# A change to a kernel

A Trainium2 kernel in raw Bass. Each change is traced through the code before it is run; then its result is given, and at the end why.

## The inputs

The reference program's inputs, by name, type and shape:

~~~text
x: float32 [2, 256, 64, 64]
L0_conv_w_qkv: float32 [768, 256]
L0_conv_w_proj: float32 [256, 256]
L1_conv_g_w: float32 [256, 256]
L1_conv_g_b: float32 [256]
L1_conv_theta_w: float32 [64, 64]
L1_conv_theta_b: float32 [64]
L1_conv_phi_w: float32 [64, 192]
L1_conv_phi_b: float32 [64]
L1_conv_W_w: float32 [256, 256]
L1_conv_W_b: float32 [256]
L1_conv_bn_gamma: float32 [256]
L1_conv_bn_beta: float32 [256]
L1_conv_bn_mean: float32 [256]
L1_conv_bn_var: float32 [256]
~~~

## The kernel

This version passes the check below. Parts that the changes do not touch are left out, as marked.

~~~python
from collections import namedtuple
from contextlib import ExitStack
import concourse.bass as bass
from concourse import mybir
ALU = mybir.AluOpType
ACT = mybir.ActivationFunctionType
AX = mybir.AxisListType
F32 = mybir.dt.float32
F16 = mybir.dt.float16
BF16 = mybir.dt.bfloat16
I32 = mybir.dt.int32
B, C, H, W = 2, 256, 64, 64
N = H * W
CT = C // 128
HEADS, D = 8, 32
G = 4
NG = HEADS // G
CH = 512
NC = N // CH
JT = N // 128
CM = C // 4
M = N // 4
MT = M // 128
LP = G * CH // 128
# ... lines 25 to 33 left out
SCORE = 1.0 / (QS * QS * float(D) ** 0.5)
GROUP = 3
RING = 36
SUM_D = [2, 6, 9, 13, 16, 20, 23, 27]
SUM_V = [j for j in range(JT) if j not in SUM_D]
ADDS = len(SUM_V) - 1
UNITS = NC * JT * G
GROUPS = -(-UNITS // GROUP)
def group_size(k):
    return min(GROUP, UNITS - k * GROUP)
def exps_through(c, j):
# ... lines 45 to 51 stand in the diff
    first = exps_through(0, JT - 1) + SUMS_A
    start = first - (first * GROUP / 2 - BEHIND) / rate
    done, at = [], 0
    for k in range(GROUPS):
        ready = 2 * (min((k + 1) * GROUP, UNITS) // G)
        share = int(rate * (k + 1 - start)) - 2 * sum(1 for n in SUM_STEPS if n <= k)
        to = ready if k == GROUPS - 1 else min(ready, share)
        to -= to % (2 * JT) in (1, 2 * JT - 1)
        at = max(at, to)
# ... lines 61 to 69 stand in the diff
FIRST = 3
SIDES_AT = [[] for _ in range(JT)]
for _s in range(FIRST, len(SIDES)):
    SIDES_AT[(_s - FIRST) * (JT - 1) // (len(SIDES) - FIRST)].append(_s)
assert SUM_V[:2] == [0, 1] and RING % GROUP == 0 and RING % G == 0
Part = namedtuple("Part", "tensor tensor_end scalar vector vector_end gpsimd sync sems signals")
KB = 1024
def conv_seq(nc, x, wqkv, wproj, gw, tw, pw, ww, vectors, biases, out, r_dram, r1_dram):
    x_v = x.rearrange("b (t p) n -> b p t n", p=128)
    out_v = out.rearrange("b (t p) n -> b p t n", p=128)
    with ExitStack() as root:
# ... lines 81 to 84 left out
        def sb(ctx, name, shape, dt=F32):
            return ctx.enter_context(nc.sbuf_tensor(unique(name), shape, dt))
        def sem(ctx, name):
            return ctx.enter_context(nc.semaphore(unique(name)))
        scores6 = root.enter_context(nc.psum_tensor("scores6", [128, 6 * CH], F32))
        bank = [scores6[:, i * 3 * CH:(i + 1) * 3 * CH] for i in range(2)]
        psOL = root.enter_context(nc.psum_tensor("psOL", [128, 2 * CH], F32))
# ... lines 92 to 101 left out
        spread = sb(root, "spread", [64, 128])
# ... lines 103 to 106 left out
        L = sb(root, "L", [128, CH])
        Ls = sb(root, "Ls", [128, NG, NC, LP])
        bound = sb(root, "bound", [128, 4])
        arena = sb(root, "arena", [128, 162 * KB // 4])
        def view(at, shape, dt=F32):
            size = 4 if dt == F32 else 2
            flat = arena[:, at // 4:(at + size * shape[0] * shape[1] * shape[2]) // 4]
            flat = flat if dt == F32 else flat.bitcast(dt)
            return flat.rearrange("p (a b c) -> p a b c", b=shape[1], c=shape[2])
        RING_AT = 56 * KB
        SUMS_AT = RING_AT + 2 * KB * RING
        LAST_AT = 56 * KB
        SECOND_AT = 72 * KB
        LATE = 104 * KB
        SPLIT_AT = [120 * KB, 136 * KB, 144 * KB, 152 * KB]
        OUT_AT = 24 * KB
        KS = view(0, (1, G, N), F16)[:, 0]
        QS2 = [view(32 * KB + 4 * KB * k, (1, G, CH), F16)[:, 0] for k in range(2)]
        V = view(40 * KB, (1, JT, G * D))[:, 0]
# ... lines 126 to 134 left out
        Ost = view(SUMS_AT + 32 * KB, (1, 1, CH))[:, 0, 0]
        wp_sb = view(SUMS_AT, (1, CT, C))[:, 0]
        OUT_OF = [2, 0, 1, 3, 4, 5, 6, 7]
        O = [view(OUT_AT + 4 * KB * OUT_OF[c], (1, NG, CH))[:, 0] for c in range(NC)]
# ... lines 139 to 141 left out
        o_dram = nc.dram_tensor("att_out", (NG, 128, N), F32, kind="Internal").ap()
# ... lines 143 to 164 left out
        def load_x(sp, b, c):
            cs = slice(c * CH, (c + 1) * CH)
# ... lines 167 to 252 left out
        def projection(g):
# ... lines 254 to 268 left out
            def tensor(pe, between):
                def unit(c, k):
# ... lines 271 to 274 left out
                    for n, (wp, xp) in enumerate(((0, Xh), (1, Xh), (0, Xl))):
# ... lines 276 to 281 left out
                        for t in range(CT):
                            last = nc.tensor.matmul(slot(w), wq[wp][:, t, outs], xp[:, t, c * CH:(c + 1) * CH],
                                                    start=(n == 0 and t == 0), stop=(n == 2 and t == CT - 1))
                    last.then_inc(s_mm, 1)
                def value_unit(c):
                    if c >= 2:
                        pe.wait_ge(s_ve, c - 1)
                    for r in range(4):
                        js = slice((4 * c + r) * 128, (4 * c + r + 1) * 128)
                        for t in range(CT):
                            for n, (xp, wp) in enumerate(((Xh, 0), (Xh, 1), (Xl, 0))):
                                last = nc.tensor.matmul(
# ... lines 294 to 303 left out
            def scalar(act, loaded, room, q_free):
                def high(c):
                    cs = slice(c * CH, (c + 1) * CH)
# ... lines 307 to 330 left out
            def vector(dve, between):
# ... lines 332 to 336 left out
                def low(c):
                    cs = slice(c * CH, (c + 1) * CH)
# ... lines 339 to 353 left out
                last = staged[(NC - 1) % 2][:, :, 0, :]
# ... lines 355 to 364 left out
            def sync(sp):
                for c in range(NC + 1):
                    if c < NC:
                        sp.wait_ge(s_ev, c + 1)
                        sp.dma_start(qk_dram[:, :, c * CH:(c + 1) * CH].rearrange("k p n -> p k n"),
                                     staged[c % 2].rearrange("p a b n -> p (a b) n")).then_inc(s_st[c % 2], 16)
                    if c:
                        d = c - 1
                        ds = slice(d * CH, (d + 1) * CH)
                        sp.wait_ge(s_st[d % 2], 16 * (d // 2 + 1))
# ... lines 375 to 377 left out
            sems = [s_mm, s_ev, s_hi, s_xh, s_xl, s_sq, s_nx, s_vm, s_ve] + s_st + s_k
            signals = dict(ev=s_ev, ve=s_ve, nx=s_nx, st=s_st, k=s_k, stacked=stacked, queries=stack_queries)
            return Part(tensor, None, scalar, vector, None, None, sync, sems, signals)
        def attention(g, ready_for, ahead):
            s_ev, s_ve, s_nx, s_st, s_k = (ready_for.signals[n] for n in ("ev", "ve", "nx", "st", "k"))
            stacked, stack_queries = ready_for.signals["stacked"], ready_for.signals["queries"]
            s_dma = [sem(root, f"s_dma{k}_{g}") for k in range(2)]
            s_ready = sem(root, f"s_ready_{g}")
            s_exp = sem(root, f"s_exp_{g}")
            s_pv = sem(root, f"s_pv_{g}")
            s_add = sem(root, f"s_add_{g}")
            s_sum = sem(root, f"s_sum_{g}")
            s_o_free = sem(root, f"s_o_free_{g}")
            s_l_free = sem(root, f"s_l_free_{g}")
            s_out = sem(root, f"s_out_{g}")
            s_inv = sem(root, f"s_inv_{g}")
            s_r = sem(root, f"s_ri_{g}")
            s_b = sem(root, f"s_b_{g}")
# ... lines 396 to 401 stand in the diff
            def sums_in(c):
                return (psO, psL)[c % 2] if c < NC - 1 else psO
            def adds_by(c):
                return (c + 1) * ADDS - (c == NC - 1)
            def sums_of_acc(pe, c):
                if c < NC - 1:
                    pe.wait_ge(s_o_free, c + 1)
                else:
                    pe.wait_ge(s_l_free, c)
                    r = (NC * JT - 1) * G % RING
                    for h in range(G):
                        nc.tensor.matmul(sums_in(c)[h * D:(h + 1) * D, :], ones[:], P[:, r + h, :],
                                         start=True, stop=False)
                pe.wait_ge(s_add, adds_by(c))
                for h in range(G):
                    last = nc.tensor.matmul(sums_in(c)[h * D:(h + 1) * D, :], ones[:], acc[c % 2][:, h, :],
                                            start=(c < NC - 1), stop=False)
                last.then_inc(s_sum, 1)
            def sums_of_dma(pe, c):
                for k in range(2):
                    pe.wait_ge(s_dma[k], 16 * len(SUM_D) * (c + 1))
                for h in range(G):
                    last = nc.tensor.matmul(sums_in(c)[h * D:(h + 1) * D, :], ones[:], accD[c % 2][:, h, :],
                                            start=False, stop=True)
                last.then_inc(s_sum, 1)
            def tensor(pe, free):
                def scores(k):
                    for i in range(group_size(k)):
# ... lines 430 to 437 left out
                        for m in range(4):
                            last = nc.tensor.matmul(bank[k % 2][m * D:(m + 1) * D, i * CH:(i + 1) * CH],
# ... lines 440 to 442 left out
                def values(n, lo, hi):
# ... lines 444 to 449 left out
                    for h in range(G):
                        last = nc.tensor.matmul(both(c)[h * D:(h + 1) * D, lo:hi], V[:, j, h * D:(h + 1) * D],
# ... lines 452 to 491 left out
            def slot_free(act, m):
# ... lines 493 to 497 left out
                else:
                    act.wait_ge(s_add, c * ADDS + adds_through(j))
# ... lines 500 to 502 left out
            def scalar(act):
                for k in range(GROUPS):
                    u, size = k * GROUP, group_size(k)
                    act.wait_ge(s_ready, k + 1)
                    if u == 30:
                        for k2 in range(2):
                            act.wait_ge(s_st[k2], 16 * NC // 2)
                    for m in range(u, u + size):
                        if m % G == 0 and m >= RING:
                            slot_free(act, (m - RING) // G)
                    nc.scalar.activation(P[:, u % RING:u % RING + size, :],
                                         bank[k % 2][:, 0:size * CH].rearrange("p (u n) -> p u n", n=CH),
                                         ACT.Exp, scale=SCORE).then_inc(s_exp, 1)
            def output_out(dve, c):
                dve.wait_ge(s_pv, (c + 1) * JT)
                if c:
                    dve.wait_ge(s_ost, 16 * c)
                elif ahead:
                    dve.wait_ge(ahead.signals["ost"], 16 * NC)
                nc.vector.tensor_copy(Ost, both(c)).then_inc(s_o_free, 1)
# ... lines 523 to 529 stand in the diff
            def vector(dve, at, room):
                dve.wait_ge(s_tr, 1)
                nc.vector.tensor_reduce(bound[:, 0:1], guard, AX.X, ALU.max).then_inc(s_b, 1)
                dve.wait_ge(s_b, 1)
                nc.vector.tensor_tensor(bound[:, 2:3], bound[:, 0:1], bound[:, 0:1], ALU.mult).then_inc(s_b, 1)
                dve.wait_ge(s_tr, 2)
                nc.vector.tensor_reduce(worst[:, at:at + 1], guard[0:1, 0:128], AX.X, ALU.max).then_inc(s_b, 1)
                if room:
                    dve.wait_ge(*room)
                for c in range(NC):
# ... lines 540 to 546 stand in the diff
                            output_out(dve, c)
                            continue
                        dve.wait_ge(s_exp, exps_through(c, j))
                        r = (c * JT + j) * G % RING
                        new = acc[c % 2]
                        if n == 0:
                            r0 = (c * JT + SUM_V[0]) * G % RING
                            old = P[:, r0:r0 + G, :]
                        else:
# ... lines 556 to 562 stand in the diff
                sums_out(dve, NC - 1)
            def gpsimd(pool, clean):
                for c in range(NC):
                    if c == 2 and clean:
                        pool.wait_ge(s_out, 16)
                        clean(pool)
                    for i, j in enumerate(SUM_D):
                        for k in range(2):
                            r = (c * JT + j) * G % RING + 2 * k
                            src = P[:, r:r + 2, :].rearrange("p h n -> p (h n)")
                            dst = accD[c % 2][:, 2 * k:2 * k + 2, :].rearrange("p h n -> p (h n)")
                            pool.wait_ge(s_exp, exps_through(c, j))
                            if i == 0:
                                if c:
                                    pool.wait_ge(s_dma[k], 16 * len(SUM_D) * c)
                                if c >= 2:
                                    pool.wait_ge(s_sum, (c - 1) * 2)
                                elif ahead:
                                    pool.wait_ge(ahead.signals["sum"], (NC - 1 + c) * 2)
                                nc.gpsimd.dma_start(dst, src).then_inc(s_dma[k], 16)
# ... lines 583 to 618 stand in the diff
            Ph = [view(SPLIT_AT[p], (1, MT, CH), F16)[:, 0] for p in range(2)]
            Pl = [view(SPLIT_AT[2 + p], (1, MT, CH), F16)[:, 0] for p in range(2)]
            P32 = view(OUT_AT, (2, MT, CH))
            junk = view(SECOND_AT, (1, 2, M))[:, 0]
# ... lines 623 to 634 left out
            TA = view(LATE, (1, 1, N), F16)[:, 0, 0]
            TB = view(LATE + 8 * KB, (1, 1, N), F16)[:, 0, 0]
            PA = view(18 * KB, (1, 1, M), F16)[:, 0, 0]
            PB = view(20 * KB, (1, 1, M), F16)[:, 0, 0]
            GTh = view(LAST_AT, (1, MT, C), F16)[:, 0]
# ... lines 640 to 652 stand in the diff
            s_mm = sem(root, "s_mm1")
            s_ev = sem(root, "s_ev1")
            s_yh = sem(root, "s_yh")
            s_yl = sem(root, "s_yl")
# ... lines 657 to 675 left out
            s_tr = sem(root, "s_tr")
# ... lines 677 to 679 left out
            s_s = sem(root, "s_s1")
            s_e = sem(root, "s_e1")
            s_h = sem(root, "s_h1")
            s_l = sem(root, "s_l1")
            s_y = sem(root, "s_y")
            s_yf = sem(root, "s_yf")
            s_res = sem(root, "s_res")
            s_st = sem(root, "s_st1")
            q = CH // 4
# ... lines 689 to 701 stand in the diff
                if b is not None:
                    pool.wait_ge(behind.signals["sum"], NC * 2)
                nc.gpsimd.memset(TB[CM:128, :].bitcast(F32), 0.0).then_inc(s_pad, 1)
# ... lines 705 to 707 left out
                for i in range(JT):
                    pool.wait_ge(s_mx, i + 1)
                    nc.gpsimd.tensor_scalar(m16[:, i:i + 1], mx[:, i:i + 1], -SCORE1, None, ALU.mult
# ... lines 711 to 713 left out
                if clean:
                    pool.wait_ge(s_e0, JT)
                    pool.wait_ge(s_r1, 32)
                    pool.wait_ge(s_row, 32)
                    pool.wait_ge(s_s, 1)
# ... lines 719 to 739 stand in the diff
                        pe.wait_ge(s_ev, u - 3)
                    for k in range(CT):
                        last = nc.tensor.matmul(slot(u % 4), wp_sb[:, k, t * 128:(t + 1) * 128],
                                                O[c][:, k, :], start=(k == 0), stop=(k == CT - 1))
                    last.then_inc(s_mm, 1)
                def theta_phi(c):
# ... lines 746 to 751 left out
                    for n, (w, y) in enumerate(terms):
                        last = nc.tensor.matmul(slot(4 + c % 2), w, y, start=(n == 0), stop=(n == len(terms) - 1))
                    last.then_inc(s_tp, 1)
                def side(s):
                    kind, x, k = SIDES[s]
# ... lines 757 to 763 stand in the diff
                                 for w, y in ((cw[0], Yh), (cw[1], Yh), (cw[0], Yl))]
                        pe.wait_ge(s_yl, CT * x + CT)
                        for n, (w, y) in enumerate(terms):
                            last = nc.tensor.matmul(side_bank(s), w, y, start=(n == 0), stop=(n == len(terms) - 1))
                    elif kind == "gt":
                        pe.wait_ge(s_gp, CT * x + CT)
                        for t in range(CT):
                            last = nc.tensor.matmul(side_bank(s)[:, 0:C], Gp[:, t, x * 128:(x + 1) * 128],
                                                    ww_sb[:, t, :], start=(t == 0), stop=(t == CT - 1))
                    else:
                        pe.wait_ge(s_mb, HALF)
                        last = nc.tensor.transpose(side_bank(s)[0:HALF, 0:128], stat[:, 0, 0:HALF], ident[:, :])
                    last.then_inc(s_side, 1)
                if b == 0:
                    pe.wait_ge(s_sp, SPREAD)
# ... lines 779 to 794 stand in the diff
                theta_phi(NC - 1)
                side(1)
                side(2)
# ... lines 798 to 801 left out
                for i in range(JT):
# ... lines 803 to 816 left out
                    for k in range(M // CH):
                        ks = slice(k * CH, (k + 1) * CH)
                        nc.tensor.matmul(two_banks(i)[:, ks], TA[:, its], PA[:, ks], start=True, stop=False)
                        last = nc.tensor.matmul(two_banks(i)[:, ks], TB[:, its], PB[:, ks],
                                                start=False, stop=True)
                    last.then_inc(s_s0, 1)
                def scores(c, p, k):
                    o = NE * p + k
                    for r in range(SZ[k]):
                        m = slice((3 * k + r) * 128, (3 * k + r + 1) * 128)
                        dst = bank[o % 2][:, r * CH:(r + 1) * CH]
                        nc.tensor.matmul(dst, PA[:, m], TA[:, bass.ds(c * CH, CH)], start=True, stop=False)
                        last = nc.tensor.matmul(dst, PB[:, m], TB[:, bass.ds(c * CH, CH)],
                                                start=False, stop=True)
                    last.then_inc(s_s, 1)
                def output(c, p, t):
# ... lines 833 to 835 left out
                    for k in range(NE):
                        pe.wait_ge(s_l, (c + 2) * NE + k + 1)
                        for m in range(3 * k, 3 * k + SZ[k]):
                            for w, v in ((GTh, Ph), (GTl, Ph), (GTh, Pl)):
                                last = nc.tensor.matmul(psOL[:, t * CH:(t + 1) * CH], w[:, m, ts],
# ... lines 841 to 870 left out
            def scalar(act, b):
# ... lines 872 to 882 left out
                def theta_high(c):
                    act.wait_ge(s_th, c + 1)
                    for rows in (TA, TB):
                        nc.scalar.activation(rows[0:CM, c * CH:(c + 1) * CH], th[:, c % 2, :], ACT.Copy,
# ... lines 887 to 891 left out
                def phi_high(k):
                    ks = slice(k * M // 2, (k + 1) * M // 2)
                    act.wait_ge(s_ph, (k + 1) * NC // 2)
                    for rows in (slice(0, CM), slice(CM, 128)):
                        nc.scalar.activation(PA[rows, ks], ph[:, ks], ACT.Copy, scale=QS).then_inc(s_pa, 1)
                if b == 0:
                    scalar_deviation(act)
                for c in range(NC + 1):
                    if c:
                        high(CT * c - 1)
                    if c >= 2:
                        theta(c - 2)
                        theta_high(c - 2)
# ... lines 905 to 913 left out
                def exp_of(i):
# ... lines 915 to 917 left out
                    nc.scalar.activation(junk[:, i % 2, :], two_banks(i), ACT.Exp, bias=stat[:, 0, i:i + 1],
# ... lines 919 to 929 left out
                def exps(c, p):
                    for k in range(NE):
                        o = NE * p + k
                        ms = slice(3 * k, 3 * k + SZ[k])
                        act.wait_ge(s_s, c * NE + k + 1)
                        act.wait_ge(s_l, c * NE + k + 1)
                        nc.scalar.activation(
                            P32[:, p, ms, :],
                            bank[o % 2][:, 0:SZ[k] * CH].rearrange("p (u n) -> p u n", n=CH),
                            ACT.Exp, scale=SCORE1).then_inc(s_e, 1)
                        act.wait_ge(s_e, c * NE + k + 1)
                        if k == 0:
                            act.wait_ge(s_y, c * 2 + 2)
                        nc.scalar.activation(Ph[p][:, ms, :], P32[:, p, ms, :], ACT.Copy, scale=PS
                                             ).then_inc(s_h, 1)
# ... lines 945 to 947 left out
            def results(dve, c):
                ns = bass.ds(c * CH, CH)
                for t in range(CT):
                    dve.wait_ge(s_y, c * 2 + t + 5)
                    nc.vector.scalar_tensor_tensor(
                        out=z[:, t, :], in0=psOL[:, t * CH:(t + 1) * CH], scalar=sA[:, t, 3:4],
                        in1=R1[:, ns], op0=ALU.mult, op1=ALU.mult).then_inc(s_yf, 1)
                    dve.wait_ge(s_yf, c * 2 + t + 3)
                    dve.wait_ge(s_st, c * 32 + 16 * (t + 1))
                    nc.vector.scalar_tensor_tensor(
# ... lines 958 to 973 stand in the diff
                    dve.wait_ge(s_mm, u + 1)
                    nc.vector.tensor_tensor(X[:, t, cs], X[:, t, cs], slot(u % 4), ALU.add).then_inc(s_ev, 1)
                def low(u):
                    c, t = divmod(u, CT)
                    cs = slice(c * CH, (c + 1) * CH)
                    dve.wait_ge(s_yh, u + 1)
                    nc.vector.scalar_tensor_tensor(out=Yl[t][:, cs], in0=X[:, t, cs], scalar=QS,
                                                   in1=Yh[t][:, cs], op0=ALU.mult, op1=ALU.subtract
                                                   ).then_inc(s_yl, 1)
                def largest(dst, src):
                    return nc.vector.tensor_reduce(
                        dst.rearrange("p (a b) -> p a b", b=W // 2),
# ... lines 986 to 991 left out
                def phi_low(k):
                    ks = slice(k * M // 2, (k + 1) * M // 2)
                    dve.wait_ge(s_pa, 2 * k + 1)
                    nc.vector.scalar_tensor_tensor(out=PB[0:CM, ks], in0=ph[:, ks], scalar=QS, in1=PA[0:CM, ks],
                                                   op0=ALU.mult, op1=ALU.subtract).then_inc(s_pb, 1)
                def theta_low(c):
                    cs = slice(c * CH, (c + 1) * CH)
# ... lines 999 to 1002 left out
                def side_out(s):
# ... lines 1004 to 1009 left out
                    elif kind == "gt":
                        dve.wait_ge(s_gh, x + 1)
                        nc.vector.scalar_tensor_tensor(out=GTl[:, x, :], in0=side_bank(s)[:, 0:C], scalar=QS,
                                                       in1=GTh[:, x, :], op0=ALU.mult, op1=ALU.subtract
# ... lines 1014 to 1016 left out
                def values_of(s):
                    kind, x, k = SIDES[s]
                    if kind == "g":
                        dve.wait_ge(s_free, s + 1)
                        nc.vector.tensor_scalar(Gp[:, k, x * q:(x + 1) * q], pooled[:, s % 2, :], YS,
                                                col[:, k, 0:1], ALU.mult, ALU.add).then_inc(s_gp, 1)
                dve.sem_inc(s_l, 2 * NE)
# ... lines 1024 to 1034 stand in the diff
                    if c >= 2:
# ... lines 1036 to 1043 stand in the diff
                        residual(CT * c)
                    if c >= 2:
                        theta_low(c - 2)
                    if c - 2 == NC // 2 - 1:
                        phi_low(0)
                    if c < NC:
                        residual(CT * c + 1)
# ... lines 1051 to 1068 left out
                dve.wait_ge(s_tr, 1)
                nc.vector.tensor_copy(m16T[:, 1, :], psL[0:HALF, 0:128]).then_inc(s_t, 1)
                dve.wait_ge(s_tr, 2)
                nc.vector.tensor_copy(sumT[:], psO[0:JT, 0:128]).then_inc(s_t, 1)
                def lows(c, p):
                    for k in range(NE):
                        ms = slice(3 * k, 3 * k + SZ[k])
                        dve.wait_ge(s_h, c * NE + k + 1)
                        nc.vector.scalar_tensor_tensor(
                            out=Pl[p][:, ms, :], in0=P32[:, p, ms, :], scalar=PS, in1=Ph[p][:, ms, :],
                            op0=ALU.mult, op1=ALU.subtract).then_inc(s_l, 1)
# ... lines 1080 to 1085 left out
                with dve.Fori(0, NC // 2 - 1) as i:
                    lows(2 * i + 2, 0)
                    results(dve, 2 * i + 1)
                    lows(2 * i + 3, 1)
# ... lines 1090 to 1109 stand in the diff
                sp.wait_ge(s_oin[(NC - 1) % 4], 16)
                output_in(sp, NC - 1)
                sp.wait_ge(s_rec, 1)
# ... lines 1113 to 1122 stand in the diff
                sp.dma_start(TB[CM:CM + 1, 0:N // 2], m16T[:, 0, :]).then_inc(s_row, 16)
                sp.wait_ge(s_t, 1)
                sp.dma_start(TB[CM:CM + 1, N // 2:N], m16T[:, 1, :]).then_inc(s_row, 16)
                sp.wait_ge(s_t, 2)
                sp.dma_start(r1_dram[dram, 0:1, :].rearrange("a (i n) -> (a i) n", n=128), sumT).then_inc(s_r1, 16)
                sp.wait_ge(s_r1, 16)
                sp.dma_start(R1, r1_dram[dram, 0:1, :].broadcast_to([128, N])).then_inc(s_r1, 16)
                sp.wait_ge(s_row, 32)
                for c in range(NC):
                    for t in range(CT):
                        sp.wait_ge(s_res, c * 2 + t + 1)
                        sp.dma_start(out_v[dram, :, t, c * CH:(c + 1) * CH], res[:, t, :]).then_inc(s_st, 16)
                    if following is not None:
                        load_x(sp, following, c)
# ... lines 1137 to 1159 stand in the diff
        attend = []
        for g in range(NG):
            attend.append(attention(g, project[g], attend[-1] if attend else None))
        layer1 = second_layer(attend[-1], [a.signals["out"] for a in attend])
        first_sems = [s for p in project + attend for s in p.sems]
# ... lines 1165 to 1168 left out
        def clean_second(pool):
            for s in layer1.sems:
# ... lines 1171 to 1173 left out
        with nc.Block() as block:
# ... lines 1175 to 1208 left out
            def _(dve):
# ... lines 1210 to 1225 left out
                nc.vector.tensor_reduce(worst[:, B * NG:B * NG + 1], worst[:, 0:B * NG], AX.X, ALU.max).then_inc(s_bn, 1)
                dve.wait_ge(s_bn, 8)
                nc.vector.tensor_scalar(safe[:], worst[:, B * NG:B * NG + 1], (LIMIT / SCORE) ** 2, None, ALU.is_le
# ... lines 1229 to 1231 left out
            def _(pool):
                gpsimd_setup(pool)
                for b in range(B):
                    attend[0].gpsimd(pool, clean_second if b else None)
                    attend[1].gpsimd(pool, None)
                    layer1.gpsimd(pool, b, clean_first if b + 1 < B else None)
            @block.sync
            def _(sp):
                sync_setup(sp)
                for b in range(B):
# ... lines 1242 to 1245 left out
                    attend[0].sync(sp, b)
                    if b:
                        sp.wait_ge(s_clean, CLEAN * b)
# ... lines 1249 to 1255 stand in the diff
        O_all = view(SUMS_AT, (1, NG, N))[:, 0]
        def general(b):
            with ExitStack():
                for g in range(NG):
                    with nc.Block() as block:
# ... lines 1261 to 1270 left out
                        def _(sp):
# ... lines 1272 to 1275 left out
                            for c in (NC - 2, NC - 1):
                                sp.wait_ge(project[g].signals["k"][c % 2], project[g].signals["stacked"](c))
                    end_phase(project[g].sems + s_x)
                    with ExitStack() as c2:
# ... lines 1280 to 1287 left out
                        s_st = sem(c2, "s_gst")
                        s_set = sem(c2, "s_gset")
                        s_s = sem(c2, "s_gs")
# ... lines 1291 to 1295 left out
                        for h in range(G):
                            rows = slice(h * D, (h + 1) * D)
                            with nc.Block() as block:
# ... lines 1299 to 1318 left out
                                def _(pe):
                                    pe.wait_ge(s_set, 2)
                                    pe.wait_ge(s_st, 16 * 5)
                                    with pe.Fori(0, JT) as it:
                                        for k in range(2):
                                            pe.wait_ge(s_m, it * 2 + k + 1)
                                            for c in range(4):
                                                last = nc.tensor.matmul(
# ... lines 1327 to 1442 left out
~~~

## The check

Each version is built for the chip and then run in the instruction-level simulator with its race detector on. The run must end, and the outputs must be finite and agree with the reference within bounds. A version can fail by a data race, a semaphore race, a deadlock, NaN or inf, wrong values, a read of memory that it has not written, or a refusal by the build. The simulator fills memory that was never written with NaN and refuses most reads of bytes that still belong to an earlier tile.

## Change 1, to the kernel above

~~~diff
--- before.py
+++ after.py
@@ -45,7 +45,7 @@
     return ((c * JT + j) * G + G - 1) // GROUP + 1
 def adds_through(j):
     return max(1, sum(1 for t in SUM_V if t <= j) - 1)
-SUMS_A, SUMS_D, BEHIND = 8, 20, 2
+SUMS_A, SUMS_D, BEHIND = 8, 14, 2
 SUM_STEPS = sorted(exps_through(c, JT - 1) + d for c in range(NC - 1) for d in (SUMS_A, SUMS_D))
 def halves_by_step():
     rate = (2 * JT + 4) * GROUP / (G * JT)
@@ -61,9 +61,6 @@
         done.append(at)
     return done
 HALVES = halves_by_step()
-BY_DMA = [3, 4, 5, 6]
-BY_PE = [c for c in range(NC) if c not in BY_DMA]
-BUFFERS = range(4)
 SIDES = [("g", c, k) for c in range(NC) for k in range(CT)] + [("gt", m, 0) for m in range(MT)]
 SIDES.insert(16, ("turn", 0, 0))
 TURNED = SIDES.index(("turn", 0, 0))
@@ -396,6 +393,8 @@
             s_tr = sem(root, f"s_tr0_{g}")
             s_q = [sem(root, f"s_q{k}_{g}") for k in range(2)]
             s_ost = sem(root, f"s_ost_{g}")
+            s_spread = sem(root, f"s_spread_{g}")
+            s_even = sem(root, f"s_even_{g}")
             guard = psL
             def both(c):
                 return (psO, psL)[c % 2]
@@ -523,7 +522,7 @@
             def sums_out(dve, c):
                 dve.wait_ge(s_sum, (c + 1) * 2)
                 if c:
-                    dve.wait_ge(s_out, 16 * c)
+                    dve.wait_ge(s_even, c)
                 elif ahead:
                     dve.wait_ge(ahead.signals["out"], 16 * NC)
                 nc.vector.tensor_copy(L[:], sums_in(c)).then_inc(s_l_free, 1)
@@ -540,7 +539,7 @@
                     for n in range(ADDS):
                         if n == 1 and c:
                             output_out(dve, c - 1)
-                        if n == 12 and c:
+                        if n == 9 and c:
                             sums_out(dve, c - 1)
                         j = SUM_V[n + 1]
                         if c == NC - 1 and j == JT - 1:
@@ -556,7 +555,7 @@
                             dve.wait_ge(s_add, c * ADDS + n)
                             old = new
                         nc.vector.tensor_tensor(new, old, P[:, r:r + G, :], ALU.add).then_inc(s_add, 1)
-                        if n == 16 and c:
+                        if n == 13 and c:
                             dve.wait_ge(s_out, 16 * c)
                             nc.vector.reciprocal(Ls[:, g, c - 1:c, :], Ls[:, g, c - 1:c, :]).then_inc(s_inv, 1)
             def vector_end(dve):
@@ -583,36 +582,45 @@
                             else:
                                 pool.wait_ge(s_dma[k], 16 * (c * len(SUM_D) + i))
                                 nc.gpsimd.dma_start(dst, src, accum_op=ALU.add).then_inc(s_dma[k], 16)
+                        if c and i == len(SUM_D) - 2:
+                            pool.wait_ge(s_o_free, c)
+                            pool.wait_ge(s_spread, 16 * G * c)
+                            nc.gpsimd.tensor_tensor(Ost, Ost, L[:], ALU.mult).then_inc(s_even, 1)
                 for k in range(2):
                     pool.wait_ge(s_dma[k], 16 * NC * len(SUM_D))
                 pool.dma_reset(range(s_dma[0].num, s_dma[1].num + 1))
             def sync(sp, b, early=None, following=None):
                 for c in range(NC):
                     cs = slice(c * CH, (c + 1) * CH)
-                    if c == NC - 1:
-                        sp.wait_ge(s_r, 16 * (NC - 1))
-                    if c == NC - 1 and early:
-                        sp.wait_ge(s_ready, exps_through(NC - 2, JT - 1))
-                        early(sp)
+                    last = c == NC - 1
+                    if last and following:
                         sp.wait_ge(s_ready, GROUPS)
                         following(sp)
                     if c + 2 < NC:
                         sp.wait_ge(s_ready, exps_through(c, JT - 1))
                         stack_queries(sp, c + 2, s_q[c % 2])
-                    sp.wait_ge(s_o_free, c + 1)
-                    sp.dma_start(o_dram[g, :, cs], Ost).then_inc(s_ost, 16)
+                    if last:
+                        sp.wait_ge(s_o_free, NC)
+                        sp.dma_start(o_dram[g, :, cs], Ost).then_inc(s_ost, 16)
                     sp.wait_ge(s_l_free, c + 1)
                     sp.dma_start(Ls[:, g, c:c + 1, :], L[0:128:D, :]).then_inc(s_out, 16)
-                    if c < NC - 1:
+                    if not last:
                         sp.wait_ge(s_inv, c + 1)
                         sp.dma_start(r_dram[b, g * G:(g + 1) * G, cs], Ls[:, g, c:c + 1, :]
                                      ).then_inc(s_r, 16)
-            sems = [s_ready, s_exp, s_pv, s_add, s_sum, s_o_free, s_l_free, s_out, s_inv, s_r, s_b, s_tr, s_ost] + s_dma + s_q
+                        sp.wait_ge(s_r, 16 * (c + 1))
+                        for h in range(G):
+                            sp.dma_start(L[h * D:(h + 1) * D, :], r_dram[b, g * G + h:g * G + h + 1, cs]
+                                         .broadcast_to([D, CH])).then_inc(s_spread, 16)
+                        if c == NC - 2 and early:
+                            early(sp)
+                        sp.wait_ge(s_even, c + 1)
+                        sp.dma_start(o_dram[g, :, cs], Ost).then_inc(s_ost, 16)
+            sems = [s_ready, s_exp, s_pv, s_add, s_sum, s_o_free, s_l_free, s_out, s_inv, s_r, s_b, s_tr, s_ost, s_spread, s_even] + s_dma + s_q
             signals = dict(out=s_out, sum=s_sum, ready=s_ready, exp=s_exp, l_free=s_l_free, r=s_r, room=room, ost=s_ost)
             return Part(tensor, tensor_end, scalar, vector, vector_end, gpsimd, sync, sems, signals)
         def second_layer(behind, homes):
             R1 = view(0, (1, 1, N))[:, 0, 0]
-            Rr = [view(SUMS_AT + 2 * KB * (1 + c), (1, 1, CH))[0:64, 0, 0] for c in range(3)]
             Rr_last = view(16 * KB, (1, 1, CH))[0:64, 0, 0]
             Yh = [view(SPLIT_AT[t], (1, 1, N), F16)[:, 0, 0] for t in range(CT)]
             Yl = [view(SPLIT_AT[CT + t], (1, 1, N), F16)[:, 0, 0] for t in range(CT)]
@@ -640,13 +648,11 @@
             GTl = view(LAST_AT + 4 * KB, (1, MT, C), F16)[:, 0]
             z = view(LAST_AT + 8 * KB, (1, 2, CH))[:, 0]
             res = view(LAST_AT + 12 * KB, (1, 2, CH))[:, 0]
-            Rb = [junk[:, k, :].rearrange("p (g n) -> p g n", n=CH) for k in range(2)] + [z, res]
             s_ww = sem(root, "s_ww")
             s_back = sem(root, "s_back")
             s_rec = sem(root, "s_rec")
-            s_rc = [sem(root, f"s_rc{k}") for k in range(3)]
+            s_rc = sem(root, "s_rc")
             s_bc = sem(root, "s_bc")
-            s_rb = [sem(root, f"s_rb{k}") for k in BUFFERS]
             s_norm = sem(root, "s_norm")
             s_wp = sem(root, "s_wp")
             s_oin = [sem(root, f"s_oin{k}") for k in range(4)]
@@ -689,13 +695,9 @@
             SZ = [3, 3, 2]
             NE = len(SZ)
             HALF = JT // 2
-            def rows_of(c):
-                return 0 if c == 0 else 2 if c == NC - 1 else 1
             def two_banks(i):
                 k = (i + 1) % 3
                 return scores6[:, k * 2 * CH:(k + 1) * 2 * CH]
-            def spread_to(c):
-                return psOL if c else scores6[:, 4 * CH:6 * CH]
             def side_bank(s):
                 return (psO, psL)[s % 2]
             def gpsimd(pool, b, clean):
@@ -719,21 +721,21 @@
                     pool.wait_ge(s_t, 2)
                     clean(pool)
             def tensor(pe, b, between):
-                def broadcast(c):
-                    pe.wait_ge(s_rc[rows_of(c)], 16 * NG * (2 if rows_of(c) == 1 else 1))
-                    inverse = Rr_last if c == NC - 1 else Rr[c]
-                    if c:
-                        pe.wait_ge(s_norm, BY_PE[BY_PE.index(c) - 1] + 1)
-                    if c == 1 and between:
+                def broadcast():
+                    if between:
                         pe.wait_ge(behind.signals["l_free"], NC)
+                    pe.wait_ge(s_rc, 16 * NG)
                     for g in range(NG):
                         rows = slice(32 * g, 32 * g + G)
-                        last = nc.tensor.matmul(spread_to(c)[:, g * CH:(g + 1) * CH], spread[rows, :],
-                                                inverse[rows, :], start=True, stop=True)
+                        last = nc.tensor.matmul(psOL[:, g * CH:(g + 1) * CH], spread[rows, :],
+                                                Rr_last[rows, :], start=True, stop=True)
                     last.then_inc(s_bc, 1)
                 def project(c, t):
                     u = CT * c + t
-                    pe.wait_ge(s_norm, c + 1)
+                    if t == 0:
+                        pe.wait_ge(s_oin[c % 4], 16 * (c // 4 + 1))
+                    if c == NC - 1:
+                        pe.wait_ge(s_norm, 1)
                     if u == 0:
                         pe.wait_ge(s_wp, 16)
                     if u >= 4:
@@ -757,7 +759,7 @@
                     if s >= 2:
                         pe.wait_ge(s_free, s - 1)
                     else:
-                        pe.wait_ge(s_norm, NC)
+                        pe.wait_ge(s_norm, 1)
                     if kind == "g":
                         outs = slice(2 * CM + 128 * k, 2 * CM + 128 * (k + 1))
                         terms = [(w[:, t, outs], y[t][:, x * CH:(x + 1) * CH]) for t in range(CT)
@@ -779,16 +781,13 @@
                     pe.wait_ge(s_cw, 2)
                 if between:
                     pe.wait_ge(behind.signals["exp"], GROUPS)
-                broadcast(0)
-                if between:
-                    between(pe)
                 for c in range(NC):
-                    if c + 1 in BY_PE and c:
-                        broadcast(c + 1)
+                    if c == NC - 1:
+                        broadcast()
                     for t in range(CT):
                         project(c, t)
-                        if c == 0 and t == 0:
-                            broadcast(1)
+                    if c == 0 and between:
+                        between(pe)
                     if c:
                         theta_phi(c - 1)
                 side(0)
@@ -958,16 +957,11 @@
                         out=res[:, t, :], in0=z[:, t, :], scalar=sA[:, t, 2:3],
                         in1=X[:, t, ns], op0=ALU.add, op1=ALU.add).then_inc(s_res, 1)
             def vector(dve, b, between):
-                def normalise(c):
-                    dve.wait_ge(s_oin[c % 4], 16 * (c // 4 + 1))
-                    if c in BY_PE:
-                        dve.wait_ge(s_bc, BY_PE.index(c) + 1)
-                        inverse = spread_to(c).rearrange("p (g n) -> p g n", n=CH)
-                    else:
-                        turn, k = divmod(BY_DMA.index(c), len(BUFFERS))
-                        dve.wait_ge(s_rb[k], 16 * NG * (turn + 1))
-                        inverse = Rb[k]
-                    nc.vector.tensor_tensor(O[c], O[c], inverse, ALU.mult).then_inc(s_norm, 1)
+                def normalise_last():
+                    dve.wait_ge(s_oin[(NC - 1) % 4], 16 * 2)
+                    dve.wait_ge(s_bc, 1)
+                    nc.vector.tensor_tensor(O[NC - 1], O[NC - 1], psOL.rearrange("p (g n) -> p g n", n=CH),
+                                            ALU.mult).then_inc(s_norm, 1)
                 def residual(u):
                     c, t = divmod(u, CT)
                     cs = slice(c * CH, (c + 1) * CH)
@@ -1024,11 +1018,10 @@
                 dve.sem_inc(s_y, 4)
                 dve.sem_inc(s_yf, 2)
                 dve.sem_inc(s_st, 16)
-                normalise(0)
-                if between:
-                    between(dve)
                 for c in range(NC + 1):
-                    if c == 1:
+                    if c == 1 and between:
+                        between(dve)
+                    if c == 3:
                         for n in range(NG):
                             dve.wait_ge(homes[n], 16 * NC if b is not None else 16)
                         nc.vector.reciprocal(Ls[:, :, NC - 1, :], Ls[:, :, NC - 1, :]).then_inc(s_rec, 1)
@@ -1036,8 +1029,8 @@
                         phi_pool(c - 2)
                     if c:
                         low(CT * c - 2)
-                    if c + 1 < NC:
-                        normalise(c + 1)
+                    if c + 1 == NC - 1:
+                        normalise_last()
                     if c:
                         low(CT * c - 1)
                     if c < NC:
@@ -1090,20 +1083,11 @@
                     results(dve, 2 * i + 2)
             def vector_end(dve):
                 results(dve, NC - 1)
-            def spread_rows(sp, dram, n):
-                c, k = BY_DMA[n], n % len(BUFFERS)
-                cs = slice(c * CH, (c + 1) * CH)
-                for g in range(NG):
-                    sp.dma_start(Rb[k][:, g, :], r_dram[dram, g * G:(g + 1) * G, cs].unsqueeze(1)
-                                 .broadcast_to([G, D, CH])).then_inc(s_rb[k], 16)
             def sync(sp, b, dram, following):
                 if b is not None:
                     sp.wait_ge(behind.signals["l_free"], NC)
-                for n in BUFFERS:
-                    spread_rows(sp, dram, n)
-                    c = BY_DMA[n]
-                    if c >= 4:
-                        sp.wait_ge(s_oin[c % 4], 16)
+                for c in range(4, NC - 1):
+                    sp.wait_ge(s_oin[c % 4], 16)
                     output_in(sp, c)
                 if b is not None:
                     sp.wait_ge(behind.signals["ost"], 16 * NC)
@@ -1113,10 +1097,9 @@
                 for g in range(NG):
                     sp.dma_start(r_dram[dram, g * G:(g + 1) * G, N - CH:N], Ls[:, g, NC - 1, :]).then_inc(s_back, 16)
                 sp.wait_ge(s_back, 16 * NG)
-                rows_in(sp, dram, NC - 1, Rr_last, s_rc[2])
-                for n in range(len(BUFFERS), len(BY_DMA)):
-                    sp.wait_ge(s_norm, BY_DMA[n - len(BUFFERS)] + 1)
-                    spread_rows(sp, dram, n)
+                for g in range(NG):
+                    sp.dma_start(Rr_last[32 * g:32 * g + G, :], r_dram[dram, g * G:(g + 1) * G, N - CH:N]
+                                 ).then_inc(s_rc, 16)
                 sp.dma_start(ww_sb, ww.rearrange("(t p) o -> p t o", p=128)).then_inc(s_ww, 16)
                 sp.wait_ge(s_ww, 16)
                 sp.wait_ge(s_free, TURNED + 1)
@@ -1137,23 +1120,17 @@
                 sp.wait_ge(s_st, 16 * (CT * NC + 1))
             def output_in(sp, c):
                 sp.dma_start(O[c], o_dram[:, :, c * CH:(c + 1) * CH].rearrange("g p n -> p g n")).then_inc(s_oin[c % 4], 16)
-            def rows_in(sp, dram, c, dst, signal):
-                for g in range(NG):
-                    sp.dma_start(dst[32 * g:32 * g + G, :], r_dram[dram, g * G:(g + 1) * G, c * CH:(c + 1) * CH]
-                                 ).then_inc(signal, 16)
             def first_in(sp, dram, stored):
                 for s_ost, n in stored:
                     sp.wait_ge(s_ost, 16 * n)
                 output_in(sp, 0)
-                for c in range(3):
-                    rows_in(sp, dram, c, Rr[c], s_rc[rows_of(c)])
                 sp.dma_start(wp_sb, wproj.rearrange("(t p) o -> p t o", p=128)).then_inc(s_wp, 16)
             def outputs_ahead(sp):
-                for c in range(1, 3):
+                for c in range(1, 4):
                     output_in(sp, c)
             sems = [s_ww, s_wp, s_back, s_rec, s_bc, s_norm, s_mm, s_ev, s_yh, s_yl, s_pad, s_tp, s_th, s_hi, s_lo, s_pool, s_ph,
                     s_pa, s_pb, s_side, s_free, s_gp, s_gh, s_s0, s_mx, s_m16, s_mb, s_e0, s_n, s_tr, s_t, s_row, s_r1,
-                    s_s, s_e, s_h, s_l, s_y, s_yf, s_res, s_st] + s_rc + s_rb + s_oin
+                    s_s, s_e, s_h, s_l, s_y, s_yf, s_res, s_st, s_rc] + s_oin
             signals = dict(ahead=outputs_ahead, first=first_in, yf=s_yf, st=s_st)
             return Part(tensor, None, scalar, vector, vector_end, gpsimd, sync, sems, signals)
         project = [projection(g) for g in range(NG)]
@@ -1249,7 +1226,7 @@
                         sp.sem_inc(s_past, 1)
                     project[1].sync(sp)
                     attend[1].sync(sp, b, lambda sp: layer1.signals["first"](sp, b, [(attend[0].signals["ost"], NC),
-                                                                                      (attend[1].signals["ost"], NC - 1)]),
+                                                                                      (attend[1].signals["ost"], 1)]),
                                    layer1.signals["ahead"])
                     layer1.sync(sp, b, b, b + 1 if b + 1 < B else None)
         end_phase(once + first_sems + layer1.sems)
~~~

### Trace

1. Hunks in order.
- `SUMS_D` 20→14: the PE step of `sums_of_dma`, and `HALVES`.
- `BY_DMA`, `BY_PE`, `BUFFERS` removed.
- `s_spread`, `s_even` added per g.
- `sums_out` waits `s_even` instead of `s_out`, and moves from n=12 to 9. The reciprocal moves from n=16 to 13.
- Pool gains `tensor_tensor(Ost, Ost, L)`.
- `attention.sync`: reciprocal rows return from `r_dram` into `L`, the `Ost` store follows, and `early` moves.
- `Rr`, `Rb`, `s_rb`, `rows_in` go; `s_rc` becomes one semaphore.
- `broadcast` only for the last chunk, into `psOL`; `project` waits `s_oin`, and `s_norm` for c=7.
- PE: `between(pe)` moves behind `project(0, *)`. Vector: `between(dve)` moves to c==1, the reciprocal to c==3, with `normalise_last` at c=6.
- Second-layer `sync`, `first_in`, `outputs_ahead` (now 1..3), and the wait count on `s_ost` 7→1.

2. `SUMS_D`. `SUM_V[10]` is j=12+2=14 and `SUM_V[14]` is 19. Step +14 is 42 units, about 10.5 j into the next chunk. `sums_of_dma(c)` waits `16 * 8 * (c+1)`; Pool issues the last of those at j=27 of chunk c. In `HALVES` only the steps +14 to +20 get a smaller share, and at the next +8 both counts agree. This closes.

3. New Pool multiply. Can it hang? In chunk c at i=6 Pool waits `s_o_free` ≥ c (vector, n=1 of chunk c) and `s_spread` ≥ 64c. The latter needs vector n=9 and n=13 of chunk c, so exps up to j=19. Those reuse slots of j=10, not of j=27, whose DMA sits behind the multiply. Slots of j=27 are wanted again at j=4 of the next chunk. Sync stacks queries c+2 before it blocks on chunk c's sums. No cycle appears.

4. `L` and `Ost` lifetimes. `L` is written by `sums_out(c)`, read by the `s_out` DMA, rewritten by four DMAs, then read by Pool. The rewrite follows `s_inv`, and the reciprocal waited `s_out`. The next `sums_out` waits `s_even` c. `Ost` for chunk c waits `s_ost` 16c, and that store follows `s_even`. Row h of `r_dram` goes to partitions 32h..32h+31, the partitions `both(c)[h * D:(h + 1) * D]` uses. Both Pool operands are SBUF fp32 [128,512], so no PSUM operand appears. It closes at `sp.wait_ge(s_even, c + 1)`.

5. `early` lost `s_ready, exps_through(NC - 2, JT - 1)`. `O[0]` is 24+8=32 KiB, which is `QS2[0]`, last read by chunk 6 scores. `early` now follows `s_l_free` 7, which vector gives in chunk 7 at n=9 after exps of chunk 7. Those follow the chunk 6 scores. `wp_sb` at 128 KiB is likewise written after `sums_out(6)`. Closed.

6. `s_ost` count 1. Store 1 needs `s_even` 2, after `output_out(1)` waited `s_ost` 16. So 16 can only mean store 0. For `outputs_ahead`, sync has seen `s_even` 7, which Pool gives after `s_o_free` 7; `output_out(6)` had waited `s_ost` 96. Stores 0–5 have landed, so reads of chunks 1–3 are ordered. `O[3]` is 36–40 KiB, `QS2[1]`, freed by `s_ready` ≥ `GROUPS`. Chunks 4–6 wait `l_free` 8, after `output_out(7)` waited 112. Closed.

7. `broadcast` and PSUM. It writes `psOL` after `l_free` 8. `normalise_last` reads it after `s_bc`, and sides wait `s_norm` 1. `s_oin[3]` reaches 32 for c=7. Closed.

8. Moving `between`. Before, vector ran `normalise(0)`, then `between(dve)` (which is `sums_out(dve, NC - 1)`, waiting `s_sum` 16), and only then `residual(0)`. Now the c=0 trip runs `residual(0)` and `residual(1)` first, and `sums_out(7)` comes at c=1. PE issues `project(0,0)` and `project(0,1)`, then its `between`. What did the old order protect?
`s_ev` releases ScalarE's `high`, which fills `Yh`; vector's `low` takes `Yh` behind `s_yh`. `Yh[0]` is at `SPLIT_AT[0]` = 120 KiB and `Yh[1]` at 136 KiB. The ring runs from 56 to 128 KiB with 2 KiB per unit, so 120 KiB is slot (120-56)/2 = 32. `Yh[0][:, 0:512]` is the first 1 KiB of slot 32.

9. Who still reads slot 32? Slots 32–35 hold global j with j mod 9 = 8; the last is 251, chunk 7's j=27. That j is in `SUM_D`, so Pool's last accumulating DMA reads `P[:, 32:34, :]` for k=0. It is issued after the i=6 multiply of chunk 7.
Is its end known before `high(0)`? Vector before `residual(0)` has waited `s_pv` 256 in `output_out(7)`, plus exps, `s_add` and `s_mm` 1. That covers the value matmuls, not `s_dma`. The visible wait for the DMA is PE's `sums_of_dma(7)`, whose `s_sum` vector sees only in `sums_out(7)`, now later. `s_mm` 1 comes from `project(0,0)`, which precedes `between(pe)`. The Trainium skill's DMA page says only the full completion count shows that a DMA has finished.

10. Same question for `Yh[1]`, 136–144 KiB, `SUMS_AT` + 8..16 KiB. That is inside the 32 KiB below `Ost`, where four 8 KiB `acc`/`accD` buffers fit; their exact views are left out. `residual(1)` is also before `sums_out(7)`. If 136 KiB is `acc[1]`, PE's `sums_of_acc(7)` reads it after `project(0,1)` while `high(1)` may write it.

11. Could something else order `high`? The second layer's `scalar` lines 872–882 hold `high` and are left out, as are the bodies of the tensor ends at 452–491. A wait on the final sums there would close the suspicion. The old vector order made such a wait unnecessary. Pool carries its own `behind.signals["sum"]` wait before it touches the old ring, because it does not pass through vector. `low` writes `Yl` at 144 KiB only from c=1, after `between`, so it stays safe.

12. Remaining places. `s_rc`, `s_spread`, `s_even` are in the cleaned lists, and Pool has itself waited all of `s_spread`. `general` is not altered in the printed lines; whether it stored normalised outputs cannot be seen.

13. Weighing. The per-chunk normalisation is well ordered. The riskiest point is the residual of chunk 0 released before the last chunk's sums: printed waits leave `Yh[0]` over slot 32 unordered against the DMA read of j=27, and probably `Yh[1]` against a sum buffer. An unseen wait on the final sums before `high(0)` would save it. The forecast is a data race in SBUF, with a pass as the alternative.

Verdict before the run: it fails with a data race (chance of passing: 38 in 100).

### Result

The version failed with a data race.

~~~text
RaceCondition: Single-core race (core 0)
WRITE(arena) without proper synchronization with prior op READ(arena) that updates s_dma0_1 to 1024, but this WRITE only waited on s_dma0_1 >= 992. The prior op is SDMA packets on SWDGE queue 0 (qPoolDynamic) engines 0,1,2,3,4,5,6,7,8,9,10,11,12,13,14,15 (#254 on engine 0).
Prior Instruction I-38248 :  PL DMACopy wait:S[s_dma0_1]>=1008 out=[dt.float32@arena_set+38912:[[41472, 128], [1, 1024]]] in=[dt.float32@arena_set+30720:[[41472, 128], [1, 1024]]] queue=qPoolDynamic mode=Copy oob_is_err=True cce_op=AluOpType.add single_packet=False ant_dge_precooked=False  update:S[s_dma0_1]+=16
Current Instruction I-30639 : ACT Activation wait:S[s_ev1]>=1 out=[dt.float16@arena_set+61440:[[82944, 128], [1, 512]]] in=[dt.float32@X_set:[[8192, 128], [1, 512]], 0, 16, 0] func=ActivationFunctionType.Copy  update:S[s_yh]++1
~~~

## Trying a fix

Step 9's fault: the DMA's 1024 on `s_dma0_1` is unknown when `high(0)` follows `s_ev1` 1; 992 is the WRITE's count. The last sums must precede `residual(0)`. Also, `theta_phi(5)` likely waits for `low(11)`, behind `normalise_last`, whose `s_bc` comes after `theta_phi(5)`: a deadlock.

~~~diff
--- before.py
+++ after.py
@@ -783,5 +783,5 @@
                     pe.wait_ge(behind.signals["exp"], GROUPS)
                 for c in range(NC):
-                    if c == NC - 1:
+                    if c == NC - 2:
                         broadcast()
                     for t in range(CT):
@@ -1019,7 +1019,7 @@
                 dve.sem_inc(s_yf, 2)
                 dve.sem_inc(s_st, 16)
+                if between:
+                    between(dve)
                 for c in range(NC + 1):
-                    if c == 1 and between:
-                        between(dve)
                     if c == 3:
                         for n in range(NG):
~~~

`sums_out(7)` waits for PE's final sums, which waited for both DMA counts, so `s_ev` 1 now carries that order to both `Yh` tiles. `project(0, *)` needs no vector step, so no cycle arises there. The broadcast at c=6 needs only the reciprocal of c=3, and it precedes `theta_phi(5)`. A left-out PSUM or buffer use could still race, but the old order had the same broadcast position. A pass is likelier than not. Chance of passing: 77 in 100.

The patched version passed the check.

The run passed in the simulator; it was not run on a chip. It confirms that last sums before `residual(0)` cure the race, giving up the first residuals' overlap with them. "The last sums must precede `residual(0)`" is too strict: they need only precede `high(0)`, so step 11's wait in `scalar` should also remove this race and keep that overlap. The broadcast hunk was never tested alone, and the deadlock that it answers rests on a wait in `theta_phi` whose lines are left out. "needs only the reciprocal" is false: it also waits for `l_free` 8, which vector gives before that reciprocal, and for the loads of `Rr_last` on `s_rc`. "needs no vector step" is false: `s_wp` follows `l_free` 7.

## Why change 1 failed

The rule comes from the message and from the Trainium skill's DMA page: only the full completion count shows that a DMA has finished. The first kernel kept it because `between(dve)`, which leads to `sums_out(dve, NC - 1)`, ran before any residual, so ScalarE could not be released early. A chip is exposed too: the DMA may still be reading when ScalarE overwrites the slot, which would spoil the softmax sums (not run).

The trace in hindsight. The forecast was right. Steps 8 and 9 decided it.
Step 2 is false in "only the steps +14 to +20 get a smaller share": at +20 both versions count the step, so it is +14 to +19.
Step 9 is false in "The visible wait for the DMA is PE's": Pool also waits `16 * NC * len(SUM_D)` = 1024 before `dma_reset`, though nothing that vector waits for before `residual(0)` follows from it.
Step 7 did not ask what precedes the broadcast on PE. The change put it behind `theta_phi(5)`, a likely deadlock that no run showed.
Step 11 rested on left-out lines; the message settles that no sufficient wait stands before `high`.
Step 10 guessed the buffer at 136 KiB; the message shows an accumulator at 38912*4 = 152 KiB, but not that one. If the `Yh[1]` overlap is real, the patched version orders it as well.

To carry over. When work is moved ahead of a step that waited for the previous phase's last sums, list every engine that the moved work releases and check that each is still ordered, by its own wait or explicit drain or through a chain of waits, after the last read of the memory it overwrites; where a DMA reads it, a wait for the DMA's full count shows that.
